# A change to a kernel

A Trainium2 kernel in Tile for eight cores. Each change is traced through the code before it is run; then its result is given, and at the end why.

## The inputs

From the reference program:

~~~python
kernel_name = 'mk_xattn_seq_d2_seqx_r4_41390c'
~~~

The reference program's inputs, by name, type and shape, before any split over the cores:

~~~text
x: bfloat16 [32, 128, 1024]
ctx_4096: bfloat16 [32, 128, 1024]
L0_xattn_Wq: bfloat16 [128, 128]
L0_xattn_bq: bfloat16 [128]
L0_xattn_Wk: bfloat16 [128, 128]
L0_xattn_bk: bfloat16 [128]
L0_xattn_Wv: bfloat16 [128, 128]
L0_xattn_bv: bfloat16 [128]
L0_xattn_Wo: bfloat16 [128, 128]
L0_xattn_bo: bfloat16 [128]
L0_xattn_gn_w: bfloat16 [128]
L0_xattn_gn_b: bfloat16 [128]
L1_xattn_Wq: bfloat16 [1024, 1024]
L1_xattn_Aq: bfloat16 [1024, 16]
L1_xattn_Bq: bfloat16 [16, 1024]
L1_xattn_Wk: bfloat16 [1024, 256]
L1_xattn_Ak: bfloat16 [1024, 16]
L1_xattn_Bk: bfloat16 [16, 256]
L1_xattn_Wv: bfloat16 [1024, 256]
L1_xattn_Av: bfloat16 [1024, 16]
L1_xattn_Bv: bfloat16 [16, 256]
L1_xattn_Wo: bfloat16 [1024, 1024]
L1_xattn_Ao: bfloat16 [1024, 16]
L1_xattn_Bo: bfloat16 [16, 1024]
~~~

## The kernel

This version passes the check below.

~~~python
import math
import concourse.bass as bass
from concourse import mybir
from concourse.libnrt import (
    PhysicalAddress,
    get_dma_mask_from_physical,
    logical_to_physical_core_id,
)
BF = mybir.dt.bfloat16
F32 = mybir.dt.float32
ALU = mybir.AluOpType
ACT = mybir.ActivationFunctionType
AX = mybir.AxisListType
ENG = mybir.EngineType
NB = 4
NWARM = 8
C = 128
L = 1024
KC = 8
EPS = 1e-5
def input_shard_spec():
    eight = ("core_a", "core_b", "hbm")
    return {"x": (eight, None, None), "ctx_4096": (eight, None, None)}
def kernel(tc, ins, outs):
    nc = tc.nc
    out = outs[0]
    x_d, y_d = ins["x"], ins["ctx_4096"]
    i0 = lambda n: ins["L0_xattn_" + n]
    i1 = lambda n: ins["L1_xattn_" + n]
    col = lambda ap: ap[:].unsqueeze(1)
    from contextlib import ExitStack
    with ExitStack() as es:
        cst = es.enter_context(tc.tile_pool(name="cst", bufs=1))
        wts = es.enter_context(tc.tile_pool(name="wts", bufs=1))
        big = es.enter_context(tc.tile_pool(name="big", bufs=1))
        wk2 = es.enter_context(tc.tile_pool(name="wk2", bufs=2))
        rcv = es.enter_context(tc.tile_pool(name="rcv", bufs=1))
        drm = es.enter_context(tc.tile_pool(name="drm", bufs=1, space=bass.MemoryType.DRAM))
        psS = es.enter_context(tc.tile_pool(name="psS", bufs=2, space=bass.MemoryType.PSUM))
        psP = es.enter_context(tc.tile_pool(name="psP", bufs=2, space=bass.MemoryType.PSUM))
        psM = es.enter_context(tc.tile_pool(name="psM", bufs=2, space=bass.MemoryType.PSUM))
        kp = lambda ap: ap[:, :].rearrange("(k p) n -> p k n", p=128)
        SC0 = 1.0 / math.sqrt(128.0)
        SC1 = 1.0 / math.sqrt(32.0)
        warm = cst.tile([128, 512], BF, name="warm")
        nc.vector.memset(warm[:], 0.0)
        wrm1 = cst.tile([128, 1], F32, name="wrm1")
        nc.scalar.activation(out=wrm1[:], in_=warm[:, 0:1], func=ACT.Exp)
        idb = cst.tile([128, 128], BF, name="idb")
        nc.gpsimd.memset(idb[:], 0.0)
        nc.gpsimd.affine_select(out=idb[:], in_=idb[:], compare_op=ALU.not_equal, fill=1.0,
                                base=0, pattern=[[-1, 128]], channel_multiplier=1)
        y = [big.tile([C, L], BF, name=f"y{b}") for b in range(NB)]
        x = [big.tile([C, L], BF, name=f"x{b}") for b in range(NB)]
        for b in range(NB):
            nc.sync.dma_start(out=y[b][:], in_=y_d[b, :, :])
        w0 = {}
        for n in ("Wk", "Wq", "Wo", "Wv"):
            w0[n] = cst.tile([C, C], BF, name="l0" + n)
            nc.sync.dma_start(out=w0[n][:], in_=i0(n)[:, :])
        akv = cst.tile([128, KC, 32], BF, name="akv")
        nc.sync.dma_start(out=akv[:, :, 0:16], in_=kp(i1("Ak")))
        nc.sync.dma_start(out=akv[:, :, 16:32], in_=kp(i1("Av")))
        bkv = cst.tile([128, 512], BF, name="bkv")
        nc.vector.memset(bkv[0:32, :], 0.0)
        wk = wts.tile([128, KC, 256], BF, name="wk")
        wv = wts.tile([128, KC, 256], BF, name="wv")
        nc.sync.dma_start(out=wk[:], in_=kp(i1("Wk")))
        nc.sync.dma_start(out=bkv[0:16, 0:256], in_=i1("Bk")[:, :])
        nc.sync.dma_start(out=bkv[16:32, 256:512], in_=i1("Bv")[:, :])
        for b in range(NB):
            nc.sync.dma_start(out=x[b][:], in_=x_d[b, :, :])
        vb = cst.tile([C, 1], BF, name="vb")
        vbo = cst.tile([C, 1], BF, name="vbo")
        vgw32 = cst.tile([C, 1], F32, name="vgw32")
        vgb32 = cst.tile([C, 1], F32, name="vgb32")
        gwB = cst.tile([C, C], BF, name="gwB")
        bkB = cst.tile([C, C], BF, name="bkB")
        bqB = cst.tile([C, C], BF, name="bqB")
        nc.gpsimd.dma_start(out=bkB[:], in_=i0("bk")[:].unsqueeze(0).to_broadcast([C, C]))
        nc.gpsimd.dma_start(out=bqB[:], in_=i0("bq")[:].unsqueeze(0).to_broadcast([C, C]))
        msk = cst.tile([128, 8, 16], BF, name="msk")
        nc.gpsimd.memset(msk[:], 0.0)
        nc.gpsimd.affine_select(out=msk[:], in_=msk[:], compare_op=ALU.is_ge, fill=-1e30,
                                base=0, pattern=[[-16, 8], [0, 16]], channel_multiplier=1)
        nc.gpsimd.affine_select(out=msk[:], in_=msk[:], compare_op=ALU.is_ge, fill=-1e30,
                                base=15, pattern=[[16, 8], [0, 16]], channel_multiplier=-1)
        nc.gpsimd.dma_start(out=vb[:], in_=col(i0("bv")))
        nc.gpsimd.dma_start(out=vbo[:], in_=col(i0("bo")))
        nc.gpsimd.dma_start(out=vgw32[:], in_=col(i0("gn_w")))
        nc.gpsimd.dma_start(out=vgb32[:], in_=col(i0("gn_b")))
        nc.gpsimd.dma_start(out=gwB[:], in_=i0("gn_w")[:].unsqueeze(0).to_broadcast([C, C]))
        aq = cst.tile([128, KC, 32], BF, name="aq")
        ao = cst.tile([128, KC, 32], BF, name="ao")
        bq = cst.tile([128, 1024], BF, name="bq")
        bo = cst.tile([128, 1024], BF, name="bo")
        yT = big.tile([128, KC, NB, 132], BF, name="yT")
        r2 = cst.tile([128, 128], BF, name="r2")
        nhalf = cst.tile([128, NB], F32, name="nhalf")
        onesN = cst.tile([128, 128], F32, name="onesN")
        onesC = cst.tile([128, 128], F32, name="onesC")
        sel = cst.tile([128, 8, 128], BF, name="sel")
        v = big.tile([128, NB, 8, 33], BF, name="v")
        nm = [cst.tile([128, 4, 32], BF, name=f"nm{i}") for i in range(2)]
        nc.vector.memset(yT[:, :, :, 128:129], 1.0)
        nc.vector.memset(r2[:], 0.0)
        nc.vector.memset(onesN[:], 1.0 / (C * L))
        nc.vector.memset(onesC[:], 1.0 / C)
        nc.vector.memset(nhalf[:], -0.5)
        nc.vector.memset(aq[:], 0.0)
        nc.vector.memset(bq[0:32, :], 0.0)
        nc.vector.memset(ao[:], 0.0)
        nc.vector.memset(bo[0:32, :], 0.0)
        nc.vector.memset(v[:, :, :, 32:33], 1.0)
        for i in range(2):
            nc.vector.memset(nm[i][:], 0.0)
        nc.sync.dma_start(out=wv[:], in_=kp(i1("Wv")))
        nc.sync.dma_start(out=aq[:, :, 0:16], in_=kp(i1("Aq")))
        nc.sync.dma_start(out=bq[0:16, :], in_=i1("Bq")[:, :])
        wq = [wts.tile([128, 2, 1024], BF, name=f"wq{h}") for h in range(4)]
        wo = [wts.tile([128, 2, 1024], BF, name=f"wo{h}") for h in range(4)]
        ld = lambda t, n, h: nc.sync.dma_start(
            out=t[h][:], in_=i1(n)[256 * h : 256 * h + 256, :].rearrange("(k p) n -> p k n", p=128))
        for h in range(4):
            ld(wq, "Wq", h)
        nc.sync.dma_start(out=ao[:, :, 0:16], in_=kp(i1("Ao")))
        nc.sync.dma_start(out=bo[0:16, :], in_=i1("Bo")[:, :])
        class Fill:
            def __init__(self):
                self.items = []
            def add(self, us, fn):
                self.items.append((us, fn))
            def take(self, us):
                while self.items and us > 0:
                    c, fn = self.items.pop(0)
                    fn()
                    us -= c
            def drain(self):
                self.take(1e9)
        hiL = cst.tile([128, 128], BF, name="hiL")
        sx = cst.tile([128, 2], F32, name="sx")
        sxs = cst.tile([128, 2, 2], BF, name="sxs")
        xj = big.tile([128, 1, L], BF, name="xj", tag="y3")
        wT = cst.tile([128, 3, 128], BF, name="wT")
        s_ = cst.tile([128, NB], F32, name="s_")
        sbk = cst.tile([128, NB, 128], F32, name="sbk")
        sbq = cst.tile([128, NB, 128], BF, name="sbq")
        g = cst.tile([128, NB, 128], BF, name="g")
        t1 = cst.tile([128, NB, 128], BF, name="t1")
        nmx = cst.tile([128, NB], F32, name="nmx")
        a_e = cst.tile([128, NB, 128], F32, name="a_e")
        a_s = cst.tile([128, NB], F32, name="a_s")
        a_r = cst.tile([128, NB], F32, name="a_r")
        a_n = cst.tile([128, NB, 128], BF, name="a_n")
        b1 = cst.tile([128, NB, 128], BF, name="b1")
        mb = cst.tile([128, NB, 128], BF, name="mb")
        mg = cst.tile([128, NB, 128], F32, name="mg")
        cv2 = cst.tile([128, NB], F32, name="cv2")
        cg = cst.tile([128, NB], F32, name="cg")
        sa = cst.tile([128, 2, 2], F32, name="sa")
        lc = cst.tile([128, 2], F32, name="lc")
        bs = cst.tile([128, 2, 2, 6], F32, name="bs")
        ba = cst.tile([128, 2, 2], F32, name="ba")
        mm_ = cst.tile([128, 2, 2], F32, name="mm")
        junk = big.tile([128, 1024], BF, name="junk", tag="y2")
        m2 = cst.tile([128, NB], F32, name="m2")
        ve = cst.tile([128, NB], F32, name="ve")
        rs = cst.tile([128, NB], F32, name="rs")
        tt = cst.tile([128, NB], F32, name="tt")
        dr = cst.tile([128, NB], F32, name="dr")
        gbb = cst.tile([128, NB], BF, name="gbb")
        gbc = cst.tile([128, NB], F32, name="gbc")
        wp = cst.tile([128, NB, 128], BF, name="wp")
        kTr = big.tile([128, 2, NB * C], BF, name="kTr")
        kT = big.tile([128, 8, NB * C], BF, name="kT")
        kd = drm.tile([128, 2, NB * C], BF, name="kd")
        ukv = cst.tile([128, 512], BF, name="ukv")
        x1T = big.tile([128, KC, NB, 128], BF, name="x1T")
        gB = cst.tile([128, NB, 128], F32, name="gB")
        rep = lambda t, n=2: t.unsqueeze(1).to_broadcast([128, n, 128])
        pair = lambda i: slice(2 * i, 2 * i + 2)
        spread = lambda b: gbb[:, b : b + 1].to_broadcast([128, 128])
        def flip(b):
            pt = psM.tile([128, KC, 128], BF, name="pt", tag="m")
            for k in range(KC):
                nc.tensor.transpose(pt[:, k, :], y[b][:, 128 * k : 128 * k + 128], idb[:])
            if b == 1:
                nc.scalar.copy(out=yT[:, :, b, 0:128], in_=pt[:])
            else:
                nc.vector.tensor_copy(out=yT[:, :, b, 0:128], in_=pt[:])
        def gram(b, pg):
            for k in range(KC):
                nc.tensor.matmul(pg[:, b % 2, 0:129], lhsT=yT[:, k, b, 0:128], rhs=yT[:, k, b, 0:129],
                                 start=(k == 0), stop=(k == KC - 1))
        def gram_end(i, pg):
            nc.vector.tensor_scalar(out=s_[:, pair(i)], in0=pg[:, :, 128:129].squeeze(2), scalar1=SC0, scalar2=None,
                                    op0=ALU.mult)
            held["g"] = nc.scalar.copy(out=g[:, pair(i), :], in_=pg[:, :, 0:128])
            sb = s_[:, pair(i)].unsqueeze(2).to_broadcast([128, 2, 128])
            held["sbq"] = nc.gpsimd.tensor_tensor(out=sbq[:, pair(i), :], in0=rep(bqB[:]), in1=sb, op=ALU.mult)
            nc.vector.tensor_tensor(out=sbk[:, pair(i), :], in0=rep(bkB[:]), in1=sb, op=ALU.mult)
        def pgram():
            return psP.tile([128, 2, 132], F32, name="pg", tag="p")
        def lora_kv():
            pu = psP.tile([128, 512], F32, name="pu", tag="p")
            for k in range(KC):
                s = k % 4
                nc.tensor.matmul(pu[32 * s : 32 * s + 32, :], lhsT=akv[:, k, :], rhs=yT[:, k, :, 0:128],
                                 start=(k < 4), stop=(k >= 4))
            nc.scalar.mul(out=ukv[:], in_=pu[:], mul=2.0)
            with tc.issue_after(held["sbq"].ins):
                for s in range(1, 4):
                    held["bkv"] = nc.gpsimd.tensor_copy(out=bkv[32 * s : 32 * s + 32, :], in_=bkv[0:32, :])
        kv = Fill()
        held = {}
        def k_mm(hh, k):
            if k == 0:
                held["pk"] = psP.tile([128, 512], F32, name="pk", tag="p")
            pk = held["pk"]
            if k < KC:
                nc.tensor.matmul(pk[:], lhsT=wk[:, k, 128 * hh : 128 * hh + 128], rhs=yT[:, k, :, 0:128],
                                 start=(k == 0), stop=False)
                return
            nc.tensor.matmul(pk[:], lhsT=bkv[:, 128 * hh : 128 * hh + 128], rhs=ukv[:], start=False, stop=True)
            nc.scalar.copy(out=kTr[:, hh, :], in_=pk[:])
            nc.sync.dma_start(out=kd[:, hh, :], in_=kTr[:, hh, :])
            for s in range(4):
                nc.sync.dma_start(out=kT[32 * s : 32 * s + 32, 4 * hh : 4 * hh + 4, :],
                                  in_=kd[:, hh, :].rearrange("(g d) t -> d g t", d=32))
            if hh:
                for h in range(4):
                    ld(wo, "Wo", h)
        def v_mm(b, k):
            if k == 0:
                held["pv"] = psP.tile([128, 512], F32, name="pv", tag="p")
            pv = held["pv"]
            if k < KC:
                nc.tensor.matmul(pv[:, 0:256], lhsT=yT[:, k, b, 0:128], rhs=wv[:, k, :],
                                 start=(k == 0), stop=False)
                return
            nc.tensor.matmul(pv[:, 0:256], lhsT=ukv[:, 128 * b : 128 * b + 128], rhs=bkv[:, 256:512],
                             start=False, stop=True)
            nc.scalar.copy(out=v[:, b, :, 0:32], in_=pv[:, 0:256].rearrange("p (g d) -> p g d", g=8))
        for hh in range(2):
            for k in range(KC + 1):
                kv.add(0.22, lambda hh=hh, k=k: k_mm(hh, k))
        for b in range(NB):
            for k in range(KC + 1):
                kv.add(0.11, lambda b=b, k=k: v_mm(b, k))
        def x1t(b, h):
            on_act = h == 0
            if on_act:
                po = psM.tile([128, 4, 128], F32, name="pox0", tag="m")
            else:
                po = psS.tile([128, 4, 128], F32, name="pox1", tag="s")
            for k in range(4):
                kk = 4 * h + k
                nc.tensor.matmul(po[:, k, :], lhsT=x[b][:, 128 * kk : 128 * kk + 128], rhs=wp[:, b, :],
                                 start=(k == 0), stop=not on_act and k == 3)
            dst = x1T[:, 4 * h : 4 * h + 4, b, :]
            if on_act:
                nc.tensor.matmul(po[:], lhsT=spread(b), rhs=rep(idb[:], 4), start=False, stop=True)
                nc.scalar.copy(out=dst, in_=po[:])
            else:
                nc.vector.tensor_tensor(out=dst, in0=po[:], in1=rep(gB[:, b, :], 4), op=ALU.add)
        with tc.manual_schedule(engines={ENG.PE}):
            pw = psP.tile([128, 512], F32, name="pw", tag="p")
            for i in range(NWARM):
                nc.tensor.matmul(pw[:], lhsT=warm[:, 0:128], rhs=warm[:], start=True, stop=True)
            flip(0)
            flip(1)
            flip(2)
            pg0 = pgram()
            gram(0, pg0)
            flip(3)
            for t, p in ((r2, 0), (hiL, 32)):
                nc.vector.tensor_scalar(out=t[p : p + 1, :], in0=bkB[p : p + 1, :], scalar1=L * SC0, scalar2=None, op0=ALU.mult)
            nc.vector.scalar_tensor_tensor(out=r2[32:33, :], in0=bkB[32:33, :], scalar=L * SC0, in1=hiL[32:33, :],
                                           op0=ALU.mult, op1=ALU.subtract)
            gram(1, pg0)
            gram_end(0, pg0)
            ptw = psS.tile([128, 3, 128], BF, name="ptw", tag="s")
            for i, n in enumerate(("Wq", "Wk", "Wo")):
                nc.tensor.transpose(ptw[:, i, :], w0[n][:], idb[:])
            nc.scalar.copy(out=wT[:], in_=ptw[:])
            pg1 = pgram()
            gram(2, pg1)
            gram(3, pg1)
            gram_end(1, pg1)
            def first(i):
                p1 = psM.tile([128, 2, 128], F32, name="p1", tag="m")
                for j in range(2):
                    nc.tensor.matmul(p1[:, j, :], lhsT=g[:, 2 * i + j, :], rhs=wT[:, 1, :], start=True, stop=True)
                nc.vector.scalar_tensor_tensor(out=t1[:, pair(i), :], in0=p1[:], scalar=SC0, in1=sbk[:, pair(i), :],
                                               op0=ALU.mult, op1=ALU.add)
            ps = [None, None]
            def constant(i):
                ps[i] = psS.tile([128, 2, 128], F32, name="ps", tag="s")
                nc.tensor.matmul(ps[i][:], lhsT=idb[:], rhs=rep(msk[:].rearrange("p a b -> p (a b)")),
                                 start=True, stop=False)
                nc.tensor.matmul(ps[i][:], lhsT=bqB[:], rhs=rep(r2[:]), start=False, stop=False)
            def scores(i):
                for j in range(2):
                    nc.tensor.matmul(ps[i][:, j, :], lhsT=sbq[:, 2 * i + j, :], rhs=wT[:, 1, :], start=False, stop=False)
                nc.tensor.matmul(ps[i][:], lhsT=wT[:, 0, :], rhs=t1[:, pair(i), :], start=False, stop=True)
                nc.vector.tensor_reduce(out=nmx[:, pair(i)], in_=ps[i][:], axis=AX.X, op=ALU.max, negate=True)
                for j in range(2):
                    b = 2 * i + j
                    nc.scalar.activation(out=a_e[:, b, :], in_=ps[i][:, j, :], func=ACT.Exp, bias=nmx[:, b : b + 1],
                                         accum_out=a_s[:, b : b + 1])
            def soft(i):
                nc.vector.reciprocal(out=a_r[:, pair(i)], in_=a_s[:, pair(i)])
                nc.vector.tensor_tensor(out=a_n[:, pair(i), :], in0=a_e[:, pair(i), :],
                                        in1=a_r[:, pair(i)].unsqueeze(2).to_broadcast([128, 2, 128]), op=ALU.mult)
            def outer(i):
                pb = psM.tile([128, 2, 128], F32, name="pb", tag="m")
                for j in range(2):
                    nc.tensor.matmul(pb[:, j, :], lhsT=a_n[:, 2 * i + j, :], rhs=wT[:, 2, :], start=True, stop=True)
                if i == 0:
                    nc.scalar.copy(out=b1[:, pair(i), :], in_=pb[:])
                else:
                    nc.vector.tensor_copy(out=b1[:, pair(i), :], in_=pb[:])
            def chan(i):
                pm = psS.tile([128, 2, 128], F32, name="pm", tag="s")
                nc.tensor.matmul(pm[:], lhsT=idb[:], rhs=rep(idb[:]), start=True, stop=False)
                nc.tensor.matmul(pm[:], lhsT=w0["Wv"][:], rhs=b1[:, pair(i), :], start=False, stop=True)
                nc.scalar.copy(out=mb[:, pair(i), :], in_=pm[:])
                nc.vector.tensor_tensor(out=mg[:, pair(i), :], in0=pm[:], in1=rep(gwB[:]), op=ALU.mult)
            first(0)
            constant(0)
            constant(1)
            first(1)
            lora_kv()
            scores(0)
            scores(1)
            with tc.issue_after(held["g"].ins):
                for b in range(2):
                    nc.scalar.activation(out=xj[:, 0, :], in_=x[b][:], func=ACT.Copy, accum_out=sx[:, b : b + 1])
            with tc.issue_after(held["bkv"].ins):
                for s in range(4):
                    if s:
                        nc.gpsimd.tensor_copy(out=bq[32 * s : 32 * s + 32, :], in_=bq[0:32, :])
                    held["sel"] = nc.gpsimd.tensor_copy(
                        out=sel[32 * s : 32 * s + 32, :, :],
                        in_=idb[32 * s : 32 * s + 32, 32 * s : 32 * s + 8].unsqueeze(2).to_broadcast([32, 8, 128]),
                    )
            soft(0)
            soft(1)
            kv.take(1.6)
            outer(0)
            kv.take(0.4)
            outer(1)
            chan(0)
            kv.take(0.4)
            chan(1)
            pcv = psM.tile([128, NB], F32, name="pcv", tag="m")
            for b in range(NB):
                nc.tensor.matmul(pcv[:, b : b + 1], lhsT=b1[:, b, :], rhs=vb[:], start=True, stop=True)
            nc.vector.tensor_tensor(out=cv2[:], in0=pcv[:], in1=vbo[:].to_broadcast([128, NB]), op=ALU.add)
            nc.vector.tensor_scalar(out=lc[:], in0=cv2[:, 0:2], scalar1=float(L), scalar2=None, op0=ALU.mult)
            def square(i):
                po = psS.tile([128, 1024], F32, name="poq", tag="s")
                for h in range(2):
                    nc.tensor.matmul(po[:, 512 * h : 512 * h + 512], lhsT=mb[:, i, :],
                                     rhs=x[i][:, 512 * h : 512 * h + 512], start=True, stop=True)
                nc.scalar.activation(out=junk[:], in_=po[:], func=ACT.Square, bias=cv2[:, i : i + 1],
                                     accum_out=sa[:, 1, i : i + 1])
            def spreads(i, h):
                po = psM.tile([128, 512], F32, name="poh", tag="m")
                nc.tensor.matmul(po[:], lhsT=mb[:, 2 + i, :], rhs=x[2 + i][:, 512 * h : 512 * h + 512],
                                 start=True, stop=True)
                nc.vector.bn_stats(out=bs[:, i, h, :], in_=po[:])
                if h:
                    nc.vector.bn_aggr(out=ba[:, i, :], in_=bs[:, i, :, :].rearrange("p h s -> p (h s)"))
            square(0)
            spreads(0, 0)
            spreads(0, 1)
            square(1)
            kv.take(0.3)
            spreads(1, 0)
            kv.take(0.3)
            spreads(1, 1)
            nc.vector.tensor_copy(out=sxs[:, :, 0], in_=sx[:])
            nc.vector.tensor_tensor(out=sxs[:, :, 1], in0=sx[:], in1=sxs[:, :, 0], op=ALU.subtract)
            kv.take(0.5)
            pu0 = psM.tile([128, 2, 2], F32, name="pu0", tag="m")
            for b in range(2):
                nc.tensor.matmul(pu0[:, b, :], lhsT=mb[:, b, :], rhs=sxs[:, b, :], start=True, stop=True)
            nc.vector.tensor_reduce(out=sa[:, 0, :], in_=pu0[:], axis=AX.X, op=ALU.add)
            nc.vector.tensor_tensor(out=mm_[:, 0, :], in0=ba[:, :, 0], in1=cv2[:, 2:4], op=ALU.add)
            nc.vector.tensor_tensor(out=mm_[:, 1, :], in0=mm_[:, 0, :], in1=mm_[:, 0, :], op=ALU.mult)
            nc.vector.tensor_tensor(out=cg[:], in0=cv2[:], in1=vgw32[:].to_broadcast([128, NB]), op=ALU.mult)
            kv.take(0.7)
            pn = psM.tile([128, 2, NB], F32, name="pn0", tag="m")
            nc.tensor.matmul(pn[:, 0, 0:2], lhsT=onesN[:], rhs=lc[:], start=True, stop=False)
            for i in range(2):
                nc.tensor.matmul(pn[:, i, 0:2], lhsT=onesN[:], rhs=sa[:, i, :], start=False, stop=False)
            nc.tensor.matmul(pn[:, 1, 2:4], lhsT=onesC[:], rhs=ba[:, :, 1], start=False, stop=False)
            for i in range(2):
                nc.tensor.matmul(pn[:, i, 2:4], lhsT=onesC[:], rhs=mm_[:, i, :], start=False, stop=(i == 1))
            nc.scalar.activation(out=m2[:], in_=pn[:, 0, :], func=ACT.Square)
            nc.vector.scalar_tensor_tensor(out=ve[:], in0=pn[:, 1, :], scalar=EPS, in1=m2[:], op0=ALU.add, op1=ALU.subtract)
            rs_i = nc.gpsimd.tensor_tensor(out=rs[:], in0=ve[:], in1=nhalf[:], op=ALU.pow)
            with tc.issue_after(rs_i.ins):
                for s in range(1, 4):
                    nc.gpsimd.tensor_copy(out=bo[32 * s : 32 * s + 32, :], in_=bo[0:32, :])
            nc.vector.scalar_tensor_tensor(out=tt[:], in0=pn[:, 0, :], scalar=vgw32[:], in1=cg[:], op0=ALU.mult, op1=ALU.subtract)
            nc.scalar.activation(out=wp[:, 0, :], in_=mg[:, 0, :], func=ACT.Identity, scale=rs[:, 0:1])
            nc.vector.tensor_tensor(out=dr[:], in0=tt[:], in1=rs[:], op=ALU.mult)
            nc.vector.tensor_tensor(out=gbb[:], in0=vgb32[:].to_broadcast([128, NB]), in1=dr[:], op=ALU.subtract)
            for b in range(1, NB):
                nc.vector.tensor_scalar(out=wp[:, b, :], in0=mg[:, b, :], scalar1=rs[:, b : b + 1], scalar2=None, op0=ALU.mult)
            nc.vector.tensor_tensor(out=gbc[:], in0=vgb32[:].to_broadcast([128, NB]), in1=dr[:], op=ALU.subtract)
            kv.take(2.0)
            pgb = psS.tile([128, NB, 128], F32, name="pgb", tag="s")
            for b in range(NB):
                nc.tensor.matmul(pgb[:, b, :], lhsT=spread(b), rhs=idb[:], start=True, stop=True)
            nc.scalar.copy(out=gB[:], in_=pgb[:])
            for b in range(NB):
                for h in range(2):
                    x1t(b, h)
                    kv.take(0.2)
            kv.drain()
        qT = [[wk2.tile([128, 4, 2 * C], BF, name=f"qT{hh}") for hh in range(2)] for _ in range(2)]
        PIECES = [(0, 0, 512), (0, 512, 1024), (1, 0, 512), (1, 512, 1024), (2, 0, 512), (2, 512, 1024),
                  (3, 0, 256), (3, 256, 512), (3, 512, 768), (3, 768, 1024)]
        recv = [rcv.tile([128, 7, c1 - c0], BF, name=f"recv{i}") for i, (_, c0, c1) in enumerate(PIECES)]
        ob = [big.tile([128, c1 - c0], BF, name=f"ob{i}", tag=f"y{i}" if i < 4 else f"ob{i}") for i, (_, c0, c1) in enumerate(PIECES)]
        NS = len(PIECES)
        SW = 512
        ctxT, nmTs, cxs = {}, {}, {}
        def physical(arm, r):
            return logical_to_physical_core_id(arm.logical - arm.logical % 8 + r, arm.node_id_4, trn_type="TRN2")
        def engines(arm, r):
            return get_dma_mask_from_physical(physical(arm, r), physical(arm, 0))
        def send(i, cc):
            b, c0, c1 = PIECES[i]
            for arm in tc.SwitchCoreId([ENG.Pool], n=SW):
                me = arm.logical % 8
                if me == 0:
                    if i == 0:
                        cc.wait_entry_barrier(synchronizes=[recv[0][:]])
                    cc.wait_inc(cc.sems[i], sum(bin(engines(arm, r)).count("1") for r in range(1, 8)),
                                acquire=[recv[i][:]])
                else:
                    pa = PhysicalAddress.from_phys(physical(arm, 0), node_id=arm.node_id_4)
                    cc.remote_dma(recv[i][:, me - 1, :], ob[i][:], remote_sem=cc.sems[i], local_sem=cc.sems[NS],
                                  pid=pa.pnc, routing_id=pa.rid, dma_engine_mask=engines(arm, me))
            for arm in tc.SwitchCoreId([ENG.SP], n=SW):
                if arm.logical % 8 == 0:
                    nc.sync.dma_start(out=out[b, :, c0:c1], in_=ob[i][:])
                    nc.sync.dma_start(
                        out=out[:, :, :].rearrange("(r b) p h -> b p r h", b=NB)[b][:, 1:8, c0:c1],
                        in_=recv[i][:])
        def sends_done(cc):
            for arm in tc.SwitchCoreId([ENG.Pool], n=SW):
                me = arm.logical % 8
                if me:
                    cc.wait_inc(cc.sems[NS], NS * bin(engines(arm, me)).count("1"),
                                acquire_for_writing=[o[:] for o in ob], block_collective=True)
        fill = Fill()
        def q_work(pr_):
            xs = lambda k: x1T[:, k, 2 * pr_ : 2 * pr_ + 2, :]
            st_ = {}
            def lora():
                pu = psP.tile([128, 512], F32, name="puq", tag="p")
                for k in range(KC):
                    s = k % 4
                    nc.tensor.matmul(pu[32 * s : 32 * s + 32, 0:256], lhsT=aq[:, k, :], rhs=xs(k),
                                     start=(k < 4), stop=(k >= 4))
                st_["uq"] = wk2.tile([128, 256], BF, name="uq")
                nc.scalar.mul(out=st_["uq"][:], in_=pu[:, 0:256], mul=2.0)
            def mm(c, k):
                ns = slice(128 * c, 128 * c + 128)
                if k == 0:
                    st_["pq"] = psP.tile([128, 512], F32, name="pq", tag="p")
                pq = st_["pq"]
                if k < KC:
                    nc.tensor.matmul(pq[:, 0:256], lhsT=wq[k // 2][:, k % 2, ns], rhs=xs(k), start=(k == 0), stop=False)
                else:
                    nc.tensor.matmul(pq[:, 0:256], lhsT=bq[:, ns], rhs=st_["uq"][:], start=False, stop=True)
                    nc.scalar.copy(out=qT[pr_][c // 4][:, c % 4, :], in_=pq[:, 0:256])
            fill.add(0.4, lora)
            for c in range(8):
                for k in range(KC + 1):
                    fill.add(0.131, lambda c=c, k=k: mm(c, k))
        def o_work(b, cc):
            st_ = {}
            last = b == NB - 1
            w = 256 if last else 512
            mine = [i for i in range(NS) if PIECES[i][0] == b]
            def res(h):
                st_[h] = psP.tile([128, 512], F32, name="pf", tag="p")
                nc.tensor.matmul(st_[h][:, 0:w], lhsT=wp[:, b, :], rhs=x[b][:, w * h : w * h + w], start=True, stop=False)
            def lora():
                pu = psM.tile([128, 128], F32, name="puo", tag="m")
                for k in range(KC):
                    s = k % 4
                    nc.tensor.matmul(pu[32 * s : 32 * s + 32, :], lhsT=ao[:, k, :], rhs=ctxT[b][:, k, :],
                                     start=(k < 4), stop=(k >= 4))
                st_["uo"] = wk2.tile([128, 128], BF, name="uo")
                nc.scalar.mul(out=st_["uo"][:], in_=pu[:], mul=2.0)
            def mm(h, k):
                c0 = w * h
                pf = st_[h]
                if k < KC:
                    nc.tensor.matmul(pf[:, 0:w], lhsT=ctxT[b][:, k, :], rhs=wo[k // 2][:, k % 2, c0 : c0 + w],
                                     start=False, stop=False)
                    return
                nc.tensor.matmul(pf[:, 0:w], lhsT=st_["uo"][:], rhs=bo[:, c0 : c0 + w], start=False, stop=True)
                i = next(i for i in mine if PIECES[i][1] <= c0 < PIECES[i][2])
                o = ob[i][:, c0 - PIECES[i][1] : c0 - PIECES[i][1] + w]
                if last and h % 2:
                    nc.vector.tensor_scalar(out=o, in0=pf[:, 0:w], scalar1=gbc[:, b : b + 1], scalar2=None, op0=ALU.add)
                else:
                    nc.scalar.activation(out=o, in_=pf[:, 0:w], func=ACT.Identity, bias=gbc[:, b : b + 1])
                if c0 + w == PIECES[i][2]:
                    send(i, cc)
            n = 1024 // w
            us = w / 1950.0
            for h in range(n):
                fill.add(us, lambda h=h: res(h))
                if h == 0:
                    fill.add(0.3, lora)
                for k in range(KC + 1):
                    fill.add(us, lambda h=h, k=k: mm(h, k))
        def where(b):
            return b // 2, slice(128 * (b % 2), 128 * (b % 2) + 128), slice(128 * b, 128 * b + 128)
        def strip(half, s):
            return slice(32 * (2 * half + s), 32 * (2 * half + s) + 32)
        class Nat:
            def __init__(self, b, hh, half):
                self.b, self.hh, self.half = b, hh, half
                self.t = psS.tile([128, 2, 4, 128], F32, name="pn", tag="s")
            def mm(self, j, s):
                pr_, qs, ts = where(self.b)
                pp = strip(self.half, s)
                nc.tensor.matmul(self.t[:, s, j, :], lhsT=qT[pr_][self.hh][pp, j, qs], rhs=kT[pp, 4 * self.hh + j, ts],
                                 start=True, stop=True)
            def end(self):
                hh, half = self.hh, self.half
                nc.vector.tensor_reduce(out=nm[self.b % 2][:, 2 * half : 2 * half + 2, 4 * hh : 4 * hh + 4],
                                        in_=self.t[:], axis=AX.X, op=ALU.max, negate=True)
        class Sct:
            def __init__(self, b, hh, half):
                self.b, self.hh, self.half = b, hh, half
                self.t = psS.tile([128, 2, 4, 128], F32, name="pst", tag="s")
            def mm(self, j, s):
                pr_, qs, ts = where(self.b)
                pp = strip(self.half, s)
                nc.tensor.matmul(self.t[:, s, j, :], lhsT=kT[pp, 4 * self.hh + j, ts], rhs=qT[pr_][self.hh][pp, j, qs],
                                 start=(j == 0), stop=False)
            def mx(self, j, s):
                pp = strip(self.half, s)
                nc.tensor.matmul(self.t[:, s, j, :], lhsT=sel[pp, 4 * self.hh + j, :], rhs=nmTs[self.b][pp, :],
                                 start=False, stop=(j == 3))
            def end(self):
                self.pT = wk2.tile([128, 2, 4, 128], BF, name="pT", bufs=3)
                nc.scalar.activation(out=self.pT[:], in_=self.t[:], func=ACT.Exp, scale=SC1)
            def values(self):
                hh, half = self.hh, self.half
                pc = psM.tile([128, 4, 2, 33], F32, name="pc", tag="m")
                for s in range(2):
                    for j in range(4):
                        nc.tensor.matmul(pc[:, j, s, :], lhsT=self.pT[:, s, j, :], rhs=v[:, self.b, 4 * hh + j, :],
                                         start=True, stop=True)
                rc = wk2.tile([128, 4, 2, 1], F32, name="rc")
                nc.vector.reciprocal(out=rc[:], in_=pc[:, :, :, 32:33])
                nc.vector.tensor_tensor(out=cxs[self.b][:, 4 * hh : 4 * hh + 4, 2 * half : 2 * half + 2, :],
                                        in0=pc[:, :, :, 0:32],
                                        in1=rc[:].to_broadcast([128, 4, 2, 32]), op=ALU.mult)
        def together(a, c):
            for j in range(4):
                for t in (a, c):
                    if t is not None:
                        for s in range(2):
                            t.mm(j, s)
            for j in range(4):
                for t in (a, c):
                    if isinstance(t, Sct):
                        for s in range(2):
                            t.mx(j, s)
            for t in (a, c):
                if t is not None:
                    t.end()
        def nat_end(b):
            pt = psM.tile([128, 128], BF, name="pnt", tag="m")
            nc.tensor.transpose(pt[:], nm[b % 2][:].rearrange("p a b -> p (a b)"), idb[:])
            nmTs[b] = wk2.tile([128, 128], BF, name="nmT")
            nc.vector.tensor_copy(out=nmTs[b][:], in_=pt[:])
            cxs[b] = wk2.tile([128, 8, 4, 32], BF, name="cx")
        def sct_end(b):
            pt2 = psM.tile([128, KC, 128], BF, name="pt2", tag="m")
            cxf = cxs[b][:].rearrange("p c s d -> p (c s d)")
            for k in range(KC):
                nc.tensor.transpose(pt2[:, k, :], cxf[:, 128 * k : 128 * k + 128], idb[:])
            ctxT[b] = wk2.tile([128, KC, 128], BF, name="ctxT")
            nc.scalar.copy(out=ctxT[b][:], in_=pt2[:])
        TILES = [(hh, half) for hh in range(2) for half in range(2)]
        with tc.collective(replica_groups=[list(range(8))], shared_outs=[t[:] for t in recv], sems=NS + 1) as cc, \
                tc.manual_schedule(engines={ENG.PE}):
            q_work(0)
            fill.drain()
            q_work(1)
            for hh in range(2):
                together(Nat(0, hh, 0), Nat(0, hh, 1))
                fill.take(2.3)
            nat_end(0)
            for b in range(NB - 1):
                for i, (hh, half) in enumerate(TILES):
                    st_ = Sct(b, hh, half)
                    together(st_, Nat(b + 1, hh, 1 - half))
                    fill.take(1.3)
                    st_.values()
                nat_end(b + 1)
                fill.take(0.6)
                sct_end(b)
                o_work(b, cc)
            b = NB - 1
            for hh in range(2):
                pair = [Sct(b, hh, 0), Sct(b, hh, 1)]
                together(*pair)
                fill.take(1.3)
                pair[0].values()
                fill.take(0.8)
                pair[1].values()
            fill.take(0.8)
            sct_end(b)
            o_work(b, cc)
            fill.drain()
            sends_done(cc)
~~~

## The check

Each version is built for the chip and then run in the instruction-level simulator with its race detector on. The run must end, and the outputs must be finite and agree with the reference within bounds. A version can fail by a data race, a semaphore race, a deadlock, NaN or inf, wrong values, a read of memory that it has not written, or a refusal by the build. The simulator fills memory that was never written with NaN and refuses most reads of bytes that still belong to an earlier tile. Tile gives a tile its slot at its first write; tiles of one tag take their slots in the order in which the code first writes them, while other ready work may be reordered; a deadlock over slots is found when the kernel is built.

## Change 1, to the kernel above

~~~diff
--- before.py
+++ after.py
@@ -157,11 +157,11 @@
         mg = cst.tile([128, NB, 128], F32, name="mg")
         cv2 = cst.tile([128, NB], F32, name="cv2")
         cg = cst.tile([128, NB], F32, name="cg")
-        sa = cst.tile([128, 2, 2], F32, name="sa")
+        st = cst.tile([128, 2, NB], F32, name="st")
         lc = cst.tile([128, 2], F32, name="lc")
         bs = cst.tile([128, 2, 2, 6], F32, name="bs")
         ba = cst.tile([128, 2, 2], F32, name="ba")
-        mm_ = cst.tile([128, 2, 2], F32, name="mm")
+        mm_ = cst.tile([128, 2], F32, name="mm")
         junk = big.tile([128, 1024], BF, name="junk", tag="y2")
         m2 = cst.tile([128, NB], F32, name="m2")
         ve = cst.tile([128, NB], F32, name="ve")
@@ -187,7 +187,7 @@
             if b == 1:
                 nc.scalar.copy(out=yT[:, :, b, 0:128], in_=pt[:])
             else:
-                nc.vector.tensor_copy(out=yT[:, :, b, 0:128], in_=pt[:])
+                held["flip"] = nc.vector.tensor_copy(out=yT[:, :, b, 0:128], in_=pt[:])
         def gram(b, pg):
             for k in range(KC):
                 nc.tensor.matmul(pg[:, b % 2, 0:129], lhsT=yT[:, k, b, 0:128], rhs=yT[:, k, b, 0:129],
@@ -273,10 +273,11 @@
             pg0 = pgram()
             gram(0, pg0)
             flip(3)
-            for t, p in ((r2, 0), (hiL, 32)):
-                nc.vector.tensor_scalar(out=t[p : p + 1, :], in0=bkB[p : p + 1, :], scalar1=L * SC0, scalar2=None, op0=ALU.mult)
-            nc.vector.scalar_tensor_tensor(out=r2[32:33, :], in0=bkB[32:33, :], scalar=L * SC0, in1=hiL[32:33, :],
-                                           op0=ALU.mult, op1=ALU.subtract)
+            with tc.issue_after(held["flip"].ins):
+                for t, p in ((r2, 0), (hiL, 32)):
+                    nc.vector.tensor_scalar(out=t[p : p + 1, :], in0=bkB[p : p + 1, :], scalar1=L * SC0, scalar2=None, op0=ALU.mult)
+                nc.vector.scalar_tensor_tensor(out=r2[32:33, :], in0=bkB[32:33, :], scalar=L * SC0, in1=hiL[32:33, :],
+                                               op0=ALU.mult, op1=ALU.subtract)
             gram(1, pg0)
             gram_end(0, pg0)
             ptw = psS.tile([128, 3, 128], BF, name="ptw", tag="s")
@@ -364,7 +365,7 @@
                     nc.tensor.matmul(po[:, 512 * h : 512 * h + 512], lhsT=mb[:, i, :],
                                      rhs=x[i][:, 512 * h : 512 * h + 512], start=True, stop=True)
                 nc.scalar.activation(out=junk[:], in_=po[:], func=ACT.Square, bias=cv2[:, i : i + 1],
-                                     accum_out=sa[:, 1, i : i + 1])
+                                     accum_out=st[:, 1, i : i + 1])
             def spreads(i, h):
                 po = psM.tile([128, 512], F32, name="poh", tag="m")
                 nc.tensor.matmul(po[:], lhsT=mb[:, 2 + i, :], rhs=x[2 + i][:, 512 * h : 512 * h + 512],
@@ -383,21 +384,19 @@
             nc.vector.tensor_copy(out=sxs[:, :, 0], in_=sx[:])
             nc.vector.tensor_tensor(out=sxs[:, :, 1], in0=sx[:], in1=sxs[:, :, 0], op=ALU.subtract)
             kv.take(0.5)
-            pu0 = psM.tile([128, 2, 2], F32, name="pu0", tag="m")
+            pu0 = psM.tile([128, 2], F32, name="pu0", tag="m")
             for b in range(2):
-                nc.tensor.matmul(pu0[:, b, :], lhsT=mb[:, b, :], rhs=sxs[:, b, :], start=True, stop=True)
-            nc.vector.tensor_reduce(out=sa[:, 0, :], in_=pu0[:], axis=AX.X, op=ALU.add)
-            nc.vector.tensor_tensor(out=mm_[:, 0, :], in0=ba[:, :, 0], in1=cv2[:, 2:4], op=ALU.add)
-            nc.vector.tensor_tensor(out=mm_[:, 1, :], in0=mm_[:, 0, :], in1=mm_[:, 0, :], op=ALU.mult)
+                for j in range(2):
+                    nc.tensor.matmul(pu0[:, b : b + 1], lhsT=mb[:, b, :], rhs=sxs[:, b, j : j + 1], start=(j == 0), stop=(j == 1))
+            nc.vector.tensor_tensor(out=st[:, 0, 0:2], in0=pu0[:], in1=lc[:], op=ALU.add)
+            nc.vector.tensor_tensor(out=st[:, 0, 2:4], in0=ba[:, :, 0], in1=cv2[:, 2:4], op=ALU.add)
+            nc.vector.tensor_tensor(out=mm_[:], in0=st[:, 0, 2:4], in1=st[:, 0, 2:4], op=ALU.mult)
+            nc.vector.tensor_tensor(out=st[:, 1, 2:4], in0=mm_[:], in1=ba[:, :, 1], op=ALU.add)
             nc.vector.tensor_tensor(out=cg[:], in0=cv2[:], in1=vgw32[:].to_broadcast([128, NB]), op=ALU.mult)
-            kv.take(0.7)
+            kv.take(0.9)
             pn = psM.tile([128, 2, NB], F32, name="pn0", tag="m")
-            nc.tensor.matmul(pn[:, 0, 0:2], lhsT=onesN[:], rhs=lc[:], start=True, stop=False)
-            for i in range(2):
-                nc.tensor.matmul(pn[:, i, 0:2], lhsT=onesN[:], rhs=sa[:, i, :], start=False, stop=False)
-            nc.tensor.matmul(pn[:, 1, 2:4], lhsT=onesC[:], rhs=ba[:, :, 1], start=False, stop=False)
-            for i in range(2):
-                nc.tensor.matmul(pn[:, i, 2:4], lhsT=onesC[:], rhs=mm_[:, i, :], start=False, stop=(i == 1))
+            nc.tensor.matmul(pn[:, :, 0:2], lhsT=onesN[:], rhs=st[:, :, 0:2], start=True, stop=False)
+            nc.tensor.matmul(pn[:, :, 2:4], lhsT=onesC[:], rhs=st[:, :, 2:4], start=False, stop=True)
             nc.scalar.activation(out=m2[:], in_=pn[:, 0, :], func=ACT.Square)
             nc.vector.scalar_tensor_tensor(out=ve[:], in0=pn[:, 1, :], scalar=EPS, in1=m2[:], op0=ALU.add, op1=ALU.subtract)
             rs_i = nc.gpsimd.tensor_tensor(out=rs[:], in0=ve[:], in1=nhalf[:], op=ALU.pow)
@@ -412,18 +411,22 @@
                 nc.vector.tensor_scalar(out=wp[:, b, :], in0=mg[:, b, :], scalar1=rs[:, b : b + 1], scalar2=None, op0=ALU.mult)
             nc.vector.tensor_tensor(out=gbc[:], in0=vgb32[:].to_broadcast([128, NB]), in1=dr[:], op=ALU.subtract)
             kv.take(2.0)
-            pgb = psS.tile([128, NB, 128], F32, name="pgb", tag="s")
-            for b in range(NB):
-                nc.tensor.matmul(pgb[:, b, :], lhsT=spread(b), rhs=idb[:], start=True, stop=True)
-            nc.scalar.copy(out=gB[:], in_=pgb[:])
+            def shift_rows():
+                pgb = psS.tile([128, NB, 128], F32, name="pgb", tag="s")
+                for b in range(NB):
+                    nc.tensor.matmul(pgb[:, b, :], lhsT=spread(b), rhs=idb[:], start=True, stop=True)
+                nc.scalar.copy(out=gB[:], in_=pgb[:])
             for b in range(NB):
                 for h in range(2):
+                    if (b, h) == (0, 1):
+                        shift_rows()
                     x1t(b, h)
                     kv.take(0.2)
             kv.drain()
         qT = [[wk2.tile([128, 4, 2 * C], BF, name=f"qT{hh}") for hh in range(2)] for _ in range(2)]
-        PIECES = [(0, 0, 512), (0, 512, 1024), (1, 0, 512), (1, 512, 1024), (2, 0, 512), (2, 512, 1024),
-                  (3, 0, 256), (3, 256, 512), (3, 512, 768), (3, 768, 1024)]
+        PIECES = [(0, 0, 512), (0, 512, 1024), (1, 0, 512), (1, 512, 1024),
+                  (2, 0, 256), (2, 256, 512), (2, 512, 768), (2, 768, 1024),
+                  (3, 0, 256), (3, 256, 512), (3, 512, 768), (3, 768, 896), (3, 896, 1024)]
         recv = [rcv.tile([128, 7, c1 - c0], BF, name=f"recv{i}") for i, (_, c0, c1) in enumerate(PIECES)]
         ob = [big.tile([128, c1 - c0], BF, name=f"ob{i}", tag=f"y{i}" if i < 4 else f"ob{i}") for i, (_, c0, c1) in enumerate(PIECES)]
         NS = len(PIECES)
@@ -488,9 +491,13 @@
             st_ = {}
             last = b == NB - 1
             w = 256 if last else 512
+            n = 1024 // w
             mine = [i for i in range(NS) if PIECES[i][0] == b]
             def res(h):
-                st_[h] = psP.tile([128, 512], F32, name="pf", tag="p")
+                if h < 2:
+                    st_[h] = psP.tile([128, 512], F32, name="pf", tag="p")
+                else:
+                    st_[h] = psS.tile([128, 512], F32, name="pfs", tag="s")
                 nc.tensor.matmul(st_[h][:, 0:w], lhsT=wp[:, b, :], rhs=x[b][:, w * h : w * h + w], start=True, stop=False)
             def lora():
                 pu = psM.tile([128, 128], F32, name="puo", tag="m")
@@ -508,20 +515,23 @@
                                      start=False, stop=False)
                     return
                 nc.tensor.matmul(pf[:, 0:w], lhsT=st_["uo"][:], rhs=bo[:, c0 : c0 + w], start=False, stop=True)
-                i = next(i for i in mine if PIECES[i][1] <= c0 < PIECES[i][2])
-                o = ob[i][:, c0 - PIECES[i][1] : c0 - PIECES[i][1] + w]
-                if last and h % 2:
-                    nc.vector.tensor_scalar(out=o, in0=pf[:, 0:w], scalar1=gbc[:, b : b + 1], scalar2=None, op0=ALU.add)
-                else:
-                    nc.scalar.activation(out=o, in_=pf[:, 0:w], func=ACT.Identity, bias=gbc[:, b : b + 1])
-                if c0 + w == PIECES[i][2]:
+                on_dve = last and h % 2 == 1
+                for i in mine:
+                    p0, p1 = PIECES[i][1:]
+                    if not c0 <= p0 < c0 + w:
+                        continue
+                    if on_dve:
+                        nc.vector.tensor_scalar(out=ob[i][:], in0=pf[:, p0 - c0 : p1 - c0], scalar1=gbc[:, b : b + 1],
+                                                scalar2=None, op0=ALU.add)
+                    else:
+                        nc.scalar.activation(out=ob[i][:], in_=pf[:, p0 - c0 : p1 - c0], func=ACT.Identity,
+                                             bias=gbc[:, b : b + 1])
                     send(i, cc)
-            n = 1024 // w
             us = w / 1950.0
             for h in range(n):
                 fill.add(us, lambda h=h: res(h))
-                if h == 0:
-                    fill.add(0.3, lora)
+            fill.add(0.3, lora)
+            for h in range(n):
                 for k in range(KC + 1):
                     fill.add(us, lambda h=h, k=k: mm(h, k))
         def where(b):
@@ -538,9 +548,11 @@
                 nc.tensor.matmul(self.t[:, s, j, :], lhsT=qT[pr_][self.hh][pp, j, qs], rhs=kT[pp, 4 * self.hh + j, ts],
                                  start=True, stop=True)
             def end(self):
-                hh, half = self.hh, self.half
-                nc.vector.tensor_reduce(out=nm[self.b % 2][:, 2 * half : 2 * half + 2, 4 * hh : 4 * hh + 4],
-                                        in_=self.t[:], axis=AX.X, op=ALU.max, negate=True)
+                for i in range(2):
+                    p0 = 2 * (self.half ^ i)
+                    c0 = 4 * self.hh + 2 * i
+                    nc.vector.tensor_reduce(out=nm[self.b % 2][:, p0 : p0 + 2, c0 : c0 + 2],
+                                            in_=self.t[:, :, 2 * i : 2 * i + 2, :], axis=AX.X, op=ALU.max, negate=True)
         class Sct:
             def __init__(self, b, hh, half):
                 self.b, self.hh, self.half = b, hh, half
@@ -551,7 +563,7 @@
                 nc.tensor.matmul(self.t[:, s, j, :], lhsT=kT[pp, 4 * self.hh + j, ts], rhs=qT[pr_][self.hh][pp, j, qs],
                                  start=(j == 0), stop=False)
             def mx(self, j, s):
-                pp = strip(self.half, s)
+                pp = strip(self.half ^ (j // 2), s)
                 nc.tensor.matmul(self.t[:, s, j, :], lhsT=sel[pp, 4 * self.hh + j, :], rhs=nmTs[self.b][pp, :],
                                  start=False, stop=(j == 3))
             def end(self):
@@ -575,7 +587,7 @@
                     if t is not None:
                         for s in range(2):
                             t.mm(j, s)
-            for j in range(4):
+            for j in range(4) if isinstance(c, Sct) else (0, 2, 1, 3):
                 for t in (a, c):
                     if isinstance(t, Sct):
                         for s in range(2):
@@ -590,12 +602,22 @@
             nc.vector.tensor_copy(out=nmTs[b][:], in_=pt[:])
             cxs[b] = wk2.tile([128, 8, 4, 32], BF, name="cx")
         def sct_end(b):
-            pt2 = psM.tile([128, KC, 128], BF, name="pt2", tag="m")
+            if b == NB - 1:
+                pt2 = psM.tile([128, 4, 128], BF, name="pt2a", tag="m")
+                pt3 = psM.tile([128, 4, 128], BF, name="pt2b", tag="m")
+            else:
+                pt2 = psM.tile([128, KC, 128], BF, name="pt2", tag="m")
+                pt3 = None
             cxf = cxs[b][:].rearrange("p c s d -> p (c s d)")
             for k in range(KC):
-                nc.tensor.transpose(pt2[:, k, :], cxf[:, 128 * k : 128 * k + 128], idb[:])
+                to = pt2[:, k, :] if pt3 is None or k < 4 else pt3[:, k - 4, :]
+                nc.tensor.transpose(to, cxf[:, 128 * k : 128 * k + 128], idb[:])
             ctxT[b] = wk2.tile([128, KC, 128], BF, name="ctxT")
-            nc.scalar.copy(out=ctxT[b][:], in_=pt2[:])
+            if b == NB - 1:
+                nc.scalar.copy(out=ctxT[b][:, 0:4, :], in_=pt2[:])
+                nc.vector.tensor_copy(out=ctxT[b][:, 4:8, :], in_=pt3[:])
+            else:
+                nc.scalar.copy(out=ctxT[b][:], in_=pt2[:])
         TILES = [(hh, half) for hh in range(2) for half in range(2)]
         with tc.collective(replica_groups=[list(range(8))], shared_outs=[t[:] for t in recv], sems=NS + 1) as cc, \
                 tc.manual_schedule(engines={ENG.PE}):
@@ -624,8 +646,9 @@
                 pair[0].values()
                 fill.take(0.8)
                 pair[1].values()
-            fill.take(0.8)
+            fill.drain()
+            o_work(b, cc)
+            fill.take(0.25)
             sct_end(b)
-            o_work(b, cc)
             fill.drain()
             sends_done(cc)
~~~

### Trace

1. Hunks in order.
 - `sa` becomes `st` [128,2,NB] fp32, and `mm_` shrinks to [128,2].
 - `flip` saves its VectorE copy in `held["flip"]`. The `r2`/`hiL` writes go behind it through `issue_after`.
 - `square` accumulates into `st[:, 1, i]`. `pu0` becomes [128,2], and `st` is filled by VectorE.
 - `pn` takes two matmuls instead of six.
 - `pgb` (tag "s") moves into `shift_rows`, called before `x1t(0,1)`.
 - `PIECES` grows from 10 to 13, so `recv`, `ob` and `sems=NS+1` become 13, 13 and 14.
 - `o_work`: every `res` comes before `lora`, `res(2)` and `res(3)` use psS, and evacuation is per piece.
 - `Nat.end`: two reductions with permuted strips. `Sct.mx`: permuted strip. `together`: order (0,2,1,3) when `c` is not an `Sct`.
 - `sct_end`: two psM tiles for the last batch. The tail is reordered.

2. Statistics. Does every byte of `st` have a writer before the `pn` matmuls? `st[:,1,0:2]` comes from `accum_out`, `st[:,0,0:2]` from `pu0 + lc`, `st[:,0,2:4]` from `ba + cv2`, and `st[:,1,2:4]` from `mm_ + ba[:,:,1]`. All eight columns are covered. `lc` is L*cv2, which formerly went through `onesN`, so the sum is the same. Each VectorE add has at most one PSUM input.

3. Accumulation flags in `pn`. The first matmul writes columns 0:2 of both rows with `start=True` and clears the bank's bits. The second writes columns 2:4 with `start=False`; its bits are clear, so it overwrites. In `pu0`, b=0 finishes its j=0, j=1 pair before b=1's `start=True`, so nothing open is lost.

4. `held["flip"]`. At `issue_after`, the last call was `flip(3)`, which takes the VectorE branch. `held = {}` runs before any flip. The named copy depends only on PE transposes, and `r2` is first needed in `constant(0)`, so no cycle forms.

5. `shift_rows`. Is `gB` written before it is read? `x1t(0,0)` has `on_act` true and does not read it; `x1t(0,1)` follows the call. `pgb` releases after one ScalarE copy.

6. Pieces. For b=2, w=512, h=0 the loop meets p0=0 and 256, slicing `pf` at 0:256 and 256:512. For b=3, h=3, c0=768 meets 768 and 896, slicing 0:128 and 128:256. Each `ob[i]` is fully written before its `send`. Sends run in order 0 to 12, and `sends_done` scales by NS=13. `ob` from index 4 on totals 4·512+3·512+2·256 = 4096 bytes per partition, as before.

7. Slots in `o_work`. For b<3, `res(0)` and `res(1)` hold both psP slots while `lora` uses psM. Each slot frees at its evacuation, and the next batch's `res` comes later in the FIFO. For b=3, `fill.drain()` empties old work, and `take(0.25)` runs two items of 0.131. Then `sct_end` takes both psM slots, each released by its own copy, before `puo`. `res(2)` and `res(3)` wait only for the finished exps of psS. There is no cycle, and `ctxT[3]` exists when the deferred `lora` runs.

8. Permuted maxima. For head j in a Nat of `half`, i=j//2 puts the value at strip 2*(half^i)+s, column 4hh+j. `mx` reads `strip(half ^ (j // 2), s)` and `sel` row 4hh+j. With half=0, j=2, s=1 both give strip 3. The values agree, and the two halves cover complementary regions of `nm`.

9. Row tiles of the `mx` matmuls. `self.t` is [128,2,4,128] fp32, 2 KiB per s, so s selects one whole bank. Before the change, bank s was written only from strip 2*half+s, by `mm` and `mx` alike: one row tile per bank. Now j=0,1 come from strip 2*half+s and j=2,3 from strip 2*(1-half)+s, into the same bank and all four quadrants.

10. Can two of them be in flight together, or does one strip's queue separate them? Take half=0, with Sct banks A0, A1 and Nat banks B0, B1. The end of the first loop is `st.mm(3,0)` strip 0 to A0, `st.mm(3,1)` strip 1 to A1, `nat.mm(3,0)` strip 2 to B0, `nat.mm(3,1)` strip 3 to B1. The second loop in order (0,2,1,3) issues `mx(0,0)` strip 0 to A0, `mx(0,1)` strip 1 to A1, `mx(2,0)` strip 2 to A0, `mx(2,1)` strip 3 to A1. `mx(2,0)` follows `mx(0,0)` by two issues and uses a free row group. Each streams 128 columns. The Trainium skill's TensorE page says matmuls on different row groups run concurrently, starting about 4 ns apart, so both write A0 at once. The middle pair `mx(1,0)` strip 0 and the last `mx(3,0)` strip 2 repeat this.

11. Does anything close it? No other engine sits between these matmuls, and both are on the PE queue under `manual_schedule`, so only queue order remains. The PSUM page of the Trainium skill says different row tiles may not access one bank at the same time, that software must synchronize them, and that the hardware reports a collision. In-order completion does not prevent overlapping writes. Tile gives two TensorE instructions queue order only, which does not suffice across row tiles.

12. The final batch, two Scts in order 0,1,2,3: `a.mx(2,0)` on strip 2 follows `c.mx(1,0)` on that strip, which itself started after `a.mx(1,0)` on strip 0. That spacing largely separates the writes there; it does nothing for steps b=0 to 2.

13. Weighing. Values, slots, flags and sends hold on paper. The one fault found is step 10's pair of concurrent PE writes to one bank from two row tiles, present in every Sct/Nat step of the first three batches. The forecast is a PSUM bank conflict, counted as a data race; the remaining uncertainty is whether the check's detector models row-tile overlap within one engine.

Verdict before the run: it fails with a data race (chance of passing: 30 in 100).

### Result

The version failed with a data race.

~~~text
concourse.bass_interp.WorkerRaceCondition: Worker process crashed during simulation: 1 (exit code 1), 2 (exit code 1), 3 (exit code 1), 4 (exit code 1), 5 (exit code 1), 6 (exit code 1), 7 (exit code 1), 8 (exit code 1)
Worker 1 raised bass_rust.PsumBankConflict: PSUM bank conflict (core 0): PE WRITE(pst_869) and the earlier PE WRITE(pst_869) both use PSUM bank 0, partitions 0-31, and nothing orders them: the earlier instruction is PE instruction #774 and engine PE is only synchronized with PE instructions through #740. PSUM collision: two Tensor Engine matmuls from different row tiles (stationary operands at SBUF partitions 0 and 64, tiling mode 32x128) write the same PSUM bank quadrant (partitions 0-127 and 0-127) without ordering. The PE array runs different row tiles of one tiling mode concurrently; on tr [cut]
Prior Instruction I-887 :  PE Matmult wait:S[DVE_88]>=71 out=[dt.float32@pst_869_set:[[1024, 128], [1, 128]]] in=[dt.bfloat16@nmT_866_set:[[128, 32], [1, 128]], dt.bfloat16@sel_194_set:[[1024, 32], [1, 128]]] start_tensor_calc=False stop_tensor_calc=False tile_size=(32, 128) tile_position=(0, 0) ldweights=False  layer=timed_kernel
Current Instruction I-889 :  PE Matmult out=[dt.float32@pst_869_set+256:[[1024, 128], [1, 128]]] in=[dt.bfloat16@nmT_866_set+8192:[[128, 32], [1, 128]], dt.bfloat16@sel_194_set+65792:[[1024, 32], [1, 128]]] start_tensor_calc=False stop_tensor_calc=False tile_size=(32, 128) tile_position=(64, 0) ldweights=False  layer=timed_kernel
Prior Instruction Traceback:
File "kernel.py", line 634, in kernel
together(st_, Nat(b + 1, hh, 1 - half))
File "kernel.py", line 594, in together
t.mx(j, s)
File "kernel.py", line 567, in mx
nc.tensor.matmul(self.t[:, s, j, :], lhsT=sel[pp, 4 * self.hh + j, :], rhs=nmTs[self.b][pp, :],
~~~

## Trying a fix

Steps 9 to 11 found this: I-887 is `mx(0,0)` at position (0, 0), and I-889, output +256, is `mx(2,0)` at (64, 0), both into bank 0 of `pst_869`. Each bank needs one row tile, so the maxima must sit in their scores' strip; both permutation lines go.

~~~diff
--- before.py
+++ after.py
@@ -550,5 +550,5 @@
             def end(self):
                 for i in range(2):
-                    p0 = 2 * (self.half ^ i)
+                    p0 = 2 * self.half
                     c0 = 4 * self.hh + 2 * i
                     nc.vector.tensor_reduce(out=nm[self.b % 2][:, p0 : p0 + 2, c0 : c0 + 2],
@@ -564,5 +564,5 @@
                                  start=(j == 0), stop=False)
             def mx(self, j, s):
-                pp = strip(self.half ^ (j // 2), s)
+                pp = strip(self.half, s)
                 nc.tensor.matmul(self.t[:, s, j, :], lhsT=sel[pp, 4 * self.hh + j, :], rhs=nmTs[self.b][pp, :],
                                  start=False, stop=(j == 3))
~~~

`mm` and `mx` now write bank s only from strip 2*half+s, so queue order is enough, in the last batch too. Both reductions store to the strip that `mx` reads, and the four `Nat` tiles still fill all sixteen used places of `nm`. Order (0, 2, 1, 3) still ends on `stop`. No space or count changes. The remaining risk is a fault hidden later, in the 13 pieces, the 14 semaphores or the reordered tail, whose slots hold on paper. Chance of passing: 88 in 100.

The patched version passed the check.

The run confirms the build, the race detector and the values; the patched version was not run on a chip. The patch cures the fault and gives up only the permuted strips, so `mx` no longer draws on four row tiles per `Sct`. The split reduction and order (0, 2, 1, 3) stay, now without that use. "all sixteen used places of `nm`" is false: four strips by eight columns make thirty-two. "must" is too strong, since a wait could also order the writes.

## Why change 1 failed

The PSUM page of the Trainium skill decides it: different row tiles may not write one bank at the same time, and software has to synchronize them. Before the change `mm` and `mx` shared `strip(self.half, s)`, so each bank had one row tile and queue order sufficed.

A chip would likely be harmed too: that page reports error 1004 at four or more fp32 columns per matmul, and these write 128. Not run on a chip.

The trace in hindsight. The forecast reached the real cause. Steps 9 to 11 decided it.

Step 12 is softer than the rest: "That spacing largely separates the writes there" is an estimate, not an ordering. The failing run stopped before that batch, and the patched version has one strip per bank there.

Step 13's doubt, whether the detector models row tiles within one engine, is settled: it does. The patched version keeps the statistics, pieces, slot and tail changes, and together they passed the check, which agrees with steps 2 to 7.

To carry over. To carry over, when a change alters which partition strip feeds a small-K matmul, list the row tiles that write each PSUM bank; two of them of one tiling mode in the same PSUM bank quadrant need an ordering that PE queue order does not give.
